# A change to a kernel

A Trainium2 kernel in Tile for eight cores. Each change is traced through the code before it is run; then its result is given, and at the end why.

## The inputs

From the reference program:

~~~python
kernel_name = 'mk_conv_preact_d2_conv_nchw384_c98793'
~~~

The reference program's inputs, by name, type and shape, before any split over the cores:

~~~text
x: bfloat16 [2, 384, 128, 128]
L0_conv_w_qkv: bfloat16 [1152, 384]
L0_conv_w_dw: bfloat16 [1152, 1, 3, 3]
L0_conv_w_proj: bfloat16 [384, 384]
L0_conv_temperature: bfloat16 [8, 1, 1]
L0_conv_a1: bfloat16 [1]
L0_conv_a2: bfloat16 [1]
L0_conv_a3: bfloat16 [1]
L0_conv_a4: bfloat16 [1]
L1_conv_fft_filter: bfloat16 [384, 8, 5]
L1_conv_w_in: bfloat16 [384, 384]
L1_conv_w_dw: bfloat16 [384, 1, 3, 3]
L1_conv_w_out: bfloat16 [384, 192]
~~~

## The kernel

This version passes the check below. Lines that stand in the diff are not repeated here, as marked.

~~~python
import numpy as np
from concourse import mybir, bass
from concourse.libnrt import PhysicalAddress, get_dma_mask_from_physical, logical_to_physical_core_id
from concourse.kernels.custom_comms.operand import DstId, remote_transfer
BF = mybir.dt.bfloat16
F32 = mybir.dt.float32
AF = mybir.ActivationFunctionType
OP = mybir.AluOpType
AX = mybir.AxisListType
GROUPS = [list(range(8))]
def input_shard_spec():
    return {}
def _consts():
    c = np.arange(384)
    g = (c[:, None] // 12 == c[None, :] // 12).astype(np.float32) / 48.0
    gm = g.reshape(3, 128, 384).transpose(1, 0, 2).copy()
    percore = np.zeros((8, 128, 4), np.float32)
    for r in range(8):
        percore[r, :, 0] = r // 4
        percore[r, :, 1] = 0.0 if r % 4 == 0 else 1.0
        percore[r, :, 2] = 0.0 if r % 4 == 3 else 1.0
    basis = []
    for v in (0, 4):
        for u in (0, 4):
            basis.append((u, v, 0, 64.0))
        for u in (1, 2, 3):
            basis += [(u, v, 0, 32.0), (u, v, 1, 32.0)]
    for v in (1, 2, 3):
        for u in range(8):
            basis += [(u, v, 0, 32.0), (u, v, 1, 32.0)]
    dft = np.zeros((128, 128), np.float32)
    sel = np.zeros((40, 128), np.float32)
    hh = np.arange(8)[:, None]
    ww = np.arange(8)[None, :]
    for i, (u, v, sn, nrm) in enumerate(basis):
        ang = 2 * np.pi * ((u * hh + v * ww) % 8) / 8
        phi = np.sin(ang) if sn else np.cos(ang)
        phi = np.where(np.abs(phi) < 1e-9, 0.0, phi)
        for pw in range(2):
            d = np.zeros((8, 16), np.float32)
            d[:, 8 * pw:8 * pw + 8] = phi
            dft[:, pw * 64 + i] = d.reshape(128)
            if v in (0, 4):
                sel[u * 5 + v, pw * 64 + i] += 0.5 / nrm
                sel[((8 - u) % 8) * 5 + v, pw * 64 + i] += 0.5 / nrm
            else:
                sel[u * 5 + v, pw * 64 + i] = 1.0 / nrm
    return gm, percore, dft, np.ascontiguousarray(dft.T), sel
def kernel(tc, ins, outs):
    nc = tc.nc
    x = ins["x"]
    out = outs[0]
    V, S, G, PE = nc.vector, nc.scalar, nc.gpsimd, nc.tensor
    pid = nc.partition_id()
    gm_np, pc_np, dft_np, idft_np, sel_np = _consts()
    gm_d = nc.inline_tensor(gm_np, name="gm_tab")
# ... lines 57 to 72 stand in the diff
            return PS.tile([128, 1024], BF, name="tr", tag="mm", bufs=6)
        def sm():
            return PS.tile([128, 512], F32, name="sm", tag="sm", bufs=1)
# ... lines 76 to 82 stand in the diff
        pc = P.tile([128, 4], F32, name="pc")
        dg = P.tile([128, 27, 128], BF, name="dg")
        xo = bufA[:, 0:3 * 34 * 128].rearrange("p (k h w) -> p k h w", k=3, h=34)
        h0 = (pid % 4) * 32
        bi = pid // 4
        xrow = x[bass.ds(bi, 1), :, :, :].rearrange("b c h w -> (b c) h w").rearrange("(k p) h w -> p k h w", p=128)
        for k in range(3):
# ... lines 90 to 113 stand in the diff
        nc.sync.dma_start(out=gm[:], in_=gm_d[:, :, :])
        nc.sync.dma_start(out=xo[:, :, 0:1, :], in_=xrow[:, :, bass.ds((h0 + 127) % 128, 1), :])
        nc.sync.dma_start(out=xo[:, :, 33:34, :], in_=xrow[:, :, bass.ds((h0 + 32) % 128, 1), :])
        nc.gpsimd.dma_start(out=s_d[:, :, :].rearrange("q m c -> (q m c)").rearrange("(a b) -> a b", a=85), in_=z)
# ... lines 118 to 139 stand in the diff
            S.activation(junk, src, AF.Square, accum_out=acc[:, k, 1:2])
            S.activation(junk, src, AF.Identity, accum_out=acc[:, k, 0:1])
            for i in range(5):
                V.bn_stats(out=bn[:, k, i, :], in_=xo[:, k, 1 + 4 * i:5 + 4 * i, :].rearrange("p h w -> p (h w)"))
            V.bn_aggr(out=bno[:, k, :], in_=bn[:, k, :, :].rearrange("p a b -> p (a b)"))
        sq1 = P.tile([128, 3], F32, name="sq1")
        V.tensor_tensor(out=sq1[:], in0=bno[:, :, 0], in1=bno[:, :, 0], op=OP.mult)
        V.tensor_tensor(out=bno[:, :, 1], in0=bno[:, :, 1], in1=sq1[:], op=OP.add)
        V.tensor_scalar(out=acc[:], in0=acc[:], scalar1=1.0 / 4096, scalar2=None, op0=OP.mult)
        V.scalar_tensor_tensor(out=st1[:], in0=bno[:], scalar=2560.0 / 4096, in1=acc[:], op0=OP.mult, op1=OP.add)
        warm = P.tile([128, 1], F32, name="warm")
        V.memset(warm[:], 1.0)
        S.activation(warm[:], warm[:], AF.Sqrt)
        def finish_stats(st, tag):
            sa = P.tile([128, 8, 6], F32, name="sa" + tag)
            with tc.collective(replica_groups=GROUPS, shared_outs=[sa[:]], sems=1) as cc:
                inc = cc.remote_dma_broadcast_einops(sa[:], st[:].rearrange("p a b -> p (a b)"), remote_sem=cc.sems[0], repeat="R p f -> S p R f")
                cc.wait_inc(cc.sems[0], inc, acquire=[sa[:]])
            ss = P.tile([128, 3, 2, 3], F32, name="ss" + tag)
            V.tensor_reduce(out=ss[:].rearrange("p k s b -> p b k s")[:, 0:2], in_=sa[:].rearrange("p (b q) (k s) -> p b k s q", b=2, k=3), axis=AX.X, op=OP.add)
            d = P.tile([128, 3, 2], F32, name="d" + tag)
            V.tensor_tensor(out=d[:], in0=ss[:, :, :, 1], in1=ss[:, :, :, 0], op=OP.subtract)
            V.scalar_tensor_tensor(out=ss[:, :, :, 2], in0=d[:], scalar=pc[:, 0:1], in1=ss[:, :, :, 0], op0=OP.mult, op1=OP.add)
            q = sm()
            for k2 in range(3):
                ks = [k for k in range(3) if abs(k - k2) <= 1]
                for k in ks:
                    PE.matmul(q[:, k2 * 6:k2 * 6 + 6], lhsT=gm[:, k, k2 * 128:(k2 + 1) * 128], rhs=ss[:, k].rearrange("p s b -> p (s b)"), start=(k == ks[0]), stop=(k == ks[-1]))
            mv = P.tile([128, 3, 2, 3], F32, name="mv" + tag)
            V.tensor_copy(out=mv[:].rearrange("p k s b -> p (k s b)"), in_=q[:, 0:18])
            r = P.tile([128, 3, 3], F32, name="r" + tag)
            V.tensor_tensor(out=r[:], in0=mv[:, :, 0, :], in1=mv[:, :, 0, :], op=OP.mult)
            V.tensor_tensor(out=r[:], in0=mv[:, :, 1, :], in1=r[:], op=OP.subtract)
            V.tensor_scalar(out=r[:], in0=r[:], scalar1=0.0, scalar2=1e-5, op0=OP.max, op1=OP.add)
            S.activation(r[:], r[:], AF.Sqrt)
            mf = P.tile([128, 3, 3], F32, name="mf" + tag)
            mh = P.tile([128, 3, 3, 2], BF, name="mh" + tag)
            V.tensor_scalar(out=mf[:], in0=mv[:, :, 0, :], scalar1=-1.0, scalar2=None, op0=OP.mult)
            V.tensor_copy(out=mh[:, :, :, 0], in_=mf[:])
            V.tensor_tensor(out=mh[:, :, :, 1], in0=mf[:], in1=mh[:, :, :, 0], op=OP.subtract)
# ... lines 180 to 195 stand in the diff
                for k in range(3):
# ... lines 197 to 224 stand in the diff
        def dwconv(q, src, j, ch, taps=range(9)):
            for tt in taps:
                dy, dx = tt // 3, tt % 3
                PE.matmul(q[:], lhsT=dg[:, j * 9 + tt, :], rhs=src[:, j, 4 * ch + dy:4 * ch + dy + 4, dx:dx + 128], start=(tt == taps[0]), stop=(tt == taps[-1]))
        def v_unit_pe(u):
            ch, j = u // 3, u % 3
            q = mm()
            dwconv(q, yv, j, ch)
            S.activation(v[:, j, ch * 512:(ch + 1) * 512], q[:], AF.Copy)
        def v_unit(u):
            ch, j = u // 3, u % 3
            q = mm()
            dwconv(q, yv, j, ch, range(9 - VM))
            prev = q[:].rearrange("p (h w) -> p h w", w=128)
            for tt in range(9 - VM, 9):
                dy, dx = tt // 3, tt % 3
                if tt == 8:
                    dst = v[:, j, ch * 512:(ch + 1) * 512].rearrange("p (h w) -> p h w", w=128)
                else:
                    da = P.tile([128, 4, 128], F32, name="da", bufs=3)
# ... lines 245 to 250 stand in the diff
        temp = P.tile([48, 1], F32, name="temp")
        av_r = P.tile([48, 4], BF, name="av_r")
        av = P.tile([48, 4], F32, name="av")
        ones = P.tile([96, 96], F32, name="ones")
        G.memset(ones[:], 1.0)
        dftm = P.tile([128, 2, 128], BF, name="dftm")
# ... lines 257 to 287 stand in the diff
            wo_r = W.tile([128, 3, 192], BF, name="wo_r")
            fl_r = W.tile([128, 3, 40], BF, name="fl_r")
            dwl_r = W.tile([128, 3, 9], BF, name="dwl_r")
            dff = W.tile([128, 2, 128], F32, name="dff")
            sel = W.tile([40, 128], F32, name="sel")
            flT = W.tile([40, 384], F32, name="flT")
            fl = ins["L1_conv_fft_filter"][:, :, :].rearrange("c u v -> c (u v)")
            w1dw = ins["L1_conv_w_dw"][:, :, :, :].rearrange("c o h w -> c (o h w)")
            dq = nc.gpsimd
            dq.dma_start(out=wp_r[:], in_=ins["L0_conv_w_proj"][:, bass.ds(pid * 48, 48)].rearrange("(j p) c -> p j c", p=128))
            dq.dma_start(out=tmpr[:], in_=ins["L0_conv_temperature"][bass.ds(pid, 1), :, :].rearrange("a b c -> a (b c)").broadcast_to([48, 1]))
            for i in range(4):
                dq.dma_start(out=av_r[:, i:i + 1], in_=ins["L0_conv_a%d" % (i + 1)][:].unsqueeze(0).broadcast_to([48, 1]))
            for (j, lo, hi) in PERM:
                p0 = 64 if lo == 320 else 0
                n = hi - lo
                dq.dma_start(out=wi_r[p0:p0 + n, j, :], in_=ins["L1_conv_w_in"][lo:hi, :])
                dq.dma_start(out=fl_r[p0:p0 + n, j, :], in_=fl[lo:hi, :])
                dq.dma_start(out=dwl_r[p0:p0 + n, j, :], in_=w1dw[lo:hi, :])
# ... lines 307 to 327 stand in the diff
            t = tp([(j * 128, wp_r[:, j, :], 128, 48) for j in range(3)])
            V.tensor_copy(out=wpT[:], in_=t[0:48, 0:384])
            S.activation(warm[:], warm[:], AF.Exp)
            gs = P.tile([96, 2, 96], F32, name="gs")
            for b in range(2):
                gq = PS.tile([96, 96], F32, name="gq", tag="gq", bufs=1)
# ... lines 334 to 343 stand in the diff
            id3 = identf[0:96, 0:96].unsqueeze(1).broadcast_to([96, 2, 96])
            dd = P.tile([96, 2, 96], F32, name="dd")
            n2 = P.tile([96, 2], F32, name="n2")
            V.tensor_tensor(out=dd[:], in0=gs[:], in1=id3, op=OP.mult)
            V.tensor_reduce(out=n2[:], in_=dd[:], axis=AX.X, op=OP.add)
            V.tensor_scalar(out=n2[:], in0=n2[:], scalar1=1e-24, scalar2=None, op0=OP.max)
            S.activation(n2[:], n2[:], AF.Sqrt)
            V.reciprocal(out=n2[:], in_=n2[:])
            V.tensor_tensor(out=dd[:], in0=id3, in1=n2[:].unsqueeze(2).broadcast_to([96, 2, 96]), op=OP.mult)
            rk = sm()
            PE.matmul(rk[0:96, 0:192], lhsT=ones[:], rhs=dd[:].rearrange("p b c -> p (b c)"), start=True, stop=True)
            at = P.tile([48, 2, 48], F32, name="at")
            wk = P.tile([48, 2, 48], F32, name="wk")
            top = P.tile([48, 2, 40], F32, name="top")
            for b in range(2):
                V.scalar_tensor_tensor(out=at[:, b], in0=gs[0:48, b, 48:96], scalar=n2[0:48, b:b + 1], in1=rk[0:48, b * 96 + 48:b * 96 + 96], op0=OP.mult, op1=OP.mult)
            V.tensor_scalar(out=at[:], in0=at[:], scalar1=temp[:], scalar2=None, op0=OP.mult)
            nm = P.tile([48, 2], F32, name="nm")
            ex = P.tile([48, 2, 48], F32, name="ex")
            for rnd in range(5):
                for b in range(2):
                    cur = at if rnd == 0 else wk
                    V.max(out=top[:, b, rnd * 8:rnd * 8 + 8], in_=cur[:, b])
                    if rnd < 4:
                        V.match_replace(out=wk[:, b], in_to_replace=top[:, b, rnd * 8:rnd * 8 + 8], in_values=cur[:, b], imm_value=-3.0e38)
                if rnd == 0:
                    V.tensor_scalar(out=nm[:], in0=top[:, :, 0], scalar1=-1.0, scalar2=None, op0=OP.mult)
                    for b in range(2):
                        S.activation(ex[:, b], at[:, b], AF.Exp, bias=nm[:, b:b + 1])
            em = P.tile([48, 2, 4, 48], F32, name="em")
            sv = P.tile([48, 2, 4], F32, name="sv")
            for b in range(2):
                for i, kk_ in enumerate([24, 32, 36, 38]):
                    V.scalar_tensor_tensor(out=em[:, b, i, :], in0=at[:, b], scalar=top[:, b, kk_ - 1:kk_], in1=ex[:, b], op0=OP.is_ge, op1=OP.mult)
            V.tensor_reduce(out=sv[:], in_=em[:], axis=AX.X, op=OP.add)
            V.reciprocal(out=sv[:], in_=sv[:])
            V.tensor_tensor(out=sv[:], in0=sv[:], in1=av[:].unsqueeze(1).broadcast_to([48, 2, 4]), op=OP.mult)
            pa = P.tile([48, 2, 48], F32, name="pa")
            for b in range(2):
                V.tensor_scalar(out=pa[:, b], in0=em[:, b, 0, :], scalar1=sv[:, b, 0:1], scalar2=None, op0=OP.mult)
                for i in range(1, 4):
                    V.scalar_tensor_tensor(out=(pb[:, b, :] if i == 3 else pa[:, b]), in0=em[:, b, i, :], scalar=sv[:, b, i:i + 1], in1=pa[:, b], op0=OP.mult, op1=OP.add)
                q = sm()
                PE.matmul(q[0:48, 0:384], lhsT=pb[:, b, :], rhs=wpT[:], start=True, stop=True)
                V.tensor_copy(out=mth[:, b, :], in_=q[0:48, 0:384])
            with tc.collective(replica_groups=GROUPS, shared_outs=[mt_d.ap()], sems=1) as cc:
                inc = cc.remote_dma_broadcast_einops(mt_d.ap(), mth[:], remote_sem=cc.sems[0], repeat="R d b o -> S b (R d) o")
                cc.wait_inc(cc.sems[0], inc, acquire=[mt_d.ap()])
            while units:
                v_unit_pe(units.pop(0))
            V.tensor_copy(out=dwl[:], in_=dwl_r[:])
            V.tensor_copy(out=f00[:], in_=fl_r[:, :, 0])
            G.tensor_copy(out=dftm[:], in_=dff[:])
            for k in range(3):
                t = tp([(j * 128, wi_r[:, j, k * 128:(k + 1) * 128], 128, 128) for j in range(3)])
                S.activation(wiT[:, k, :], t[:, 0:384], AF.Copy)
            t = tp([(j * 128, wo_r[:, j, 0:128], 128, 128) for j in range(3)])
            S.activation(woT[:, 0, :], t[:, 0:384], AF.Copy)
            t = tp([(j * 128, wo_r[:, j, 128:192], 128, 64) for j in range(3)])
            S.activation(woT[0:64, 1, :], t[0:64, 0:384], AF.Copy)
            t = tp([(j * 128, fl_r[:, j, :], 128, 40) for j in range(3)])
            S.activation(flT[:], t[0:40, 0:384], AF.Copy)
            q = mm()
            PE.matmul(q[:, 0:384], lhsT=sel[:], rhs=flT[:], start=True, stop=True)
            S.activation(ftab[:], q[:, 0:384], AF.Copy)
# ... lines 409 to 420 stand in the diff
                    for k in range(3):
                        PE.matmul(q[:], lhsT=mts[:, k, j * 128:(j + 1) * 128], rhs=v[:, k, (ch // 2) * 1024:(ch // 2 + 1) * 1024].rearrange("p (h a w) -> p a h w", h=8, a=8)[:, 4 * (ch % 2):4 * (ch % 2) + 4], start=(k == 0), stop=(k == 2))
                    xs_ = x1f[:, j, ch * 512:(ch + 1) * 512]
                    V.scalar_tensor_tensor(out=xs_, in0=q[:], scalar=1.0, in1=xs_, op0=OP.mult, op1=OP.add, accum_out=a1[:, 0, j, ch:ch + 1])
                    jk = L.tile([128, 512], BF, name="jk", bufs=2)
                    if ch > 2 and (ch * 3 + j) % 3 == 2:
                        V.scalar_tensor_tensor(out=jk[:], in0=xs_, scalar=1.0, in1=xs_, op0=OP.mult, op1=OP.mult, accum_out=a1[:, 1, j, ch:ch + 1])
                    else:
                        S.activation(jk[:], xs_, AF.Square, accum_out=a1[:, 1, j, ch:ch + 1])
            st2 = P.tile([128, 3, 2], F32, name="st2")
            V.tensor_reduce(out=st2[:].rearrange("p k s -> p s k"), in_=a1[:], axis=AX.X, op=OP.add)
            V.tensor_scalar(out=st2[:], in0=st2[:], scalar1=1.0 / 4096, scalar2=None, op0=OP.mult)
            r2, mh2 = finish_stats(st2, "2")
            S.activation(warm[:], warm[:], AF.Gelu)
            wis = P.tile([128, 3, 384], F16, name="wis")
            bi_ = P.tile([128, 3], F32, name="bi_")
            scale_w(wis, wiT, r2)
            bias_cols(bi_, wis, mh2)
            V.tensor_tensor(out=bi_[:], in0=bi_[:], in1=f00[:], op=OP.mult)
# ... lines 440 to 528 stand in the diff
~~~

## The check

Each version is built for the chip and then run in the instruction-level simulator with its race detector on. The run must end, and the outputs must be finite and agree with the reference within bounds. A version can fail by a data race, a semaphore race, a deadlock, NaN or inf, wrong values, a read of memory that it has not written, or a refusal by the build. The simulator fills memory that was never written with NaN and refuses most reads of bytes that still belong to an earlier tile. Tile gives a tile its slot at its first write; tiles of one tag take their slots in the order in which the code first writes them, while other ready work may be reordered; a deadlock over slots is found when the kernel is built.

## Change 1, to the kernel above

~~~diff
--- before.py
+++ after.py
@@ -57,16 +57,17 @@
     pc_d = nc.inline_tensor(pc_np, name="pc_tab")
     dft_d = nc.inline_tensor(np.stack([dft_np, idft_np], 1), name="dft_tab")
     sel_d = nc.inline_tensor(sel_np, name="sel_tab")
-    s_d = nc.dram_tensor("s_d", [4, 255, 72], BF, kind="Internal")
+    s_d = nc.dram_tensor("s_d", [6, 255, 48], BF, kind="Internal")
     mt_d = nc.dram_tensor("mt_d", [2, 384, 384], BF, kind="Internal")
     halo_d = nc.dram_tensor("halo_d", [8, 128, 768], BF, kind="Internal")
     F16 = mybir.dt.float16
-    VM = 4
+    VM = 5
     PERM = [(0, 0, 128), (1, 192, 320), (2, 128, 192), (2, 320, 384)]
     import contextlib
     with contextlib.ExitStack() as es:
         P = es.enter_context(tc.sbuf_pool(name="P", bufs=1))
-        PS = es.enter_context(tc.tile_pool(name="PS", bufs=1, space=bass.MemoryType.PSUM))
+        es1 = es.enter_context(contextlib.ExitStack())
+        PS = es1.enter_context(tc.tile_pool(name="PS", bufs=1, space=bass.MemoryType.PSUM))
         def mm():
             return PS.tile([128, 512], F32, name="mm", tag="mm", bufs=6)
         def mt(cols=1024):
@@ -76,7 +77,7 @@
         bufA = P.tile([128, 13260], BF, name="bufA")
         bufB = P.tile([128, 13260], BF, name="bufB")
         bufV = P.tile([128, 12288], BF, name="bufV")
-        bufY = P.tile([128, 12288], BF, name="bufY")
+        bufY = P.tile([128, 24576], BF, name="bufY")
         ident = P.tile([128, 128], BF, name="ident")
         identf = P.tile([128, 128], F32, name="identf")
         gm = P.tile([128, 3, 384], F32, name="gm")
@@ -90,24 +91,24 @@
             nc.sync.dma_start(out=xo[:, k, 1:33, :], in_=xrow[:, k, bass.ds(h0, 32), :])
         wq = ins["L0_conv_w_qkv"]
         wdw = ins["L0_conv_w_dw"][:, :, :, :].rearrange("c o h w -> c (o h w)")
-        wqkT = P.tile([128, 3, 96], BF, name="wqkT")
-        wvT = P.tile([128, 3, 384], BF, name="wvT")
+        wqkT = bufV[:, 5760:8064].rearrange("p (k c) -> p k c", k=3)
+        wvT = bufV[:, 8064:9216].rearrange("p (k c) -> p k c", k=3)
         wpT = P.tile([48, 384], BF, name="wpT")
         wiT = P.tile([128, 3, 384], BF, name="wiT")
         woT = P.tile([128, 2, 384], BF, name="woT")
         dwv = P.tile([128, 3, 9], F32, name="dwv")
         dwl = P.tile([128, 3, 9], F32, name="dwl")
         f00 = P.tile([128, 3], F32, name="f00")
-        wqk_r = bufY[0:96, 2688:3072]
-        wv_r = bufY[:, 1536:2688].rearrange("p (j c) -> p j c", j=3)
+        wqk_r = bufV[0:96, 0:3072].rearrange("p (h c) -> p h c", h=8)
+        wv_r = bufV[:, 3072:4224].rearrange("p (j c) -> p j c", j=3)
         dwv_r = P.tile([128, 3, 9], BF, name="dwv_r")
         V.memset(ident[:], 0.0)
         z = bufB[0:85, 0:864]
         V.memset(z, 0.0)
         G.affine_select(out=ident[:], in_=ident[:], pattern=[[-1, 128]], compare_op=OP.not_equal, fill=1.0, base=0, channel_multiplier=1)
         V.tensor_copy(out=identf[:], in_=ident[:])
-        nc.scalar.dma_start(out=wqk_r[0:48, :], in_=wq[bass.ds(pid * 48, 48), :])
-        nc.scalar.dma_start(out=wqk_r[48:96, :], in_=wq[bass.ds(pid * 48 + 384, 48), :])
+        for i in range(2):
+            nc.scalar.dma_start(out=wqk_r[48 * i:48 * i + 48], in_=wq[384 * i:384 * i + 384, :].rearrange("(h c) x -> c h x", c=48))
         nc.scalar.dma_start(out=wv_r, in_=wq[768:1152, :].rearrange("(j p) c -> p j c", p=128))
         nc.sync.dma_start(out=pc[:], in_=pc_d[bass.ds(pid, 1), :, :].rearrange("o p f -> (o p) f"))
         nc.sync.dma_start(out=dwv_r[:], in_=wdw[768:1152, :].rearrange("(j p) t -> p j t", p=128))
@@ -118,22 +119,23 @@
         with nc.allow_non_contiguous_dma(reason="tap scatter"):
             for t in range(3):
                 for half in range(2):
-                    src = wdw[bass.ds(pid * 48 + 384 * half, 48), :].rearrange("(q c) (d e) -> e q c d", q=2, e=3)[t]
-                    nc.gpsimd.dma_start(out=s_d[2 * half:2 * half + 2, 126 + t, :].rearrange("q (c d) -> q c d", d=3), in_=src)
+                    src = wdw[bass.ds(pid * 48 + 384 * half, 48), :].rearrange("(q c) (d e) -> e q c d", q=3, e=3)[t]
+                    nc.gpsimd.dma_start(out=s_d[3 * half:3 * half + 3, 126 + t, :].rearrange("q (c d) -> q c d", d=3), in_=src)
         def tp(srcs):
             t = mt()
             for (o, a, n, m) in srcs:
                 PE.transpose(t[0:m, o:o + n], a, ident[0:n, 0:n])
             return t
-        t = tp([(k * 96, wqk_r[:, k * 128:(k + 1) * 128], 96, 128) for k in range(3)])
-        V.tensor_copy(out=wqkT[:].rearrange("p a b -> p (a b)"), in_=t[:, 0:288])
+        for k in range(3):
+            t = tp([(h * 96, wqk_r[:, h, k * 128:(k + 1) * 128], 96, 128) for h in range(8)])
+            V.tensor_copy(out=wqkT[:, k, :], in_=t[:, 0:768])
         for k in range(3):
             t = tp([(j * 128, wv_r[:, j, k * 128:(k + 1) * 128], 128, 128) for j in range(3)])
             S.activation(wvT[:, k, :], t[:, 0:384], AF.Copy)
         st1 = P.tile([128, 3, 2], F32, name="st1")
         bn = P.tile([128, 3, 5, 6], F32, name="bn")
         bno = P.tile([128, 3, 2], F32, name="bno")
-        junk = bufY[:, 0:1536]
+        junk = bufV[:, 4224:5760]
         acc = P.tile([128, 3, 2], F32, name="acc")
         for k in range(3):
             src = xo[:, k, 21:33, :].rearrange("p h w -> p (h w)")
@@ -180,16 +182,26 @@
             V.reciprocal(out=r[:], in_=r[:])
             return r, mh
         r1, mh1 = finish_stats(st1, "1")
-        wqs = P.tile([128, 2, 3, 96], F16, name="wqs")
+        wqs = P.tile([128, 3, 768], F16, name="wqs")
         wvs = P.tile([128, 3, 384], F16, name="wvs")
-        bq = P.tile([128, 2, 96], F32, name="bq")
+        bq = P.tile([128, 768], F32, name="bq")
         bv = P.tile([128, 3], F32, name="bv")
-        mB = P.tile([128, 2, 3, 2, 128], BF, name="mB")
+        mB = P.tile([128, 3, 2, 128], BF, name="mB")
         def scale_w(dst, src, r):
             V.tensor_scalar(out=dst[:, 0, :], in0=src[:, 0, :], scalar1=r[:, 0, 2:3], scalar2=None, op0=OP.mult)
             S.activation(dst[:, 1, :], src[:, 1, :], AF.Copy, scale=r[:, 1, 2:3])
             V.tensor_scalar(out=dst[:, 2, :], in0=src[:, 2, :], scalar1=r[:, 2, 2:3], scalar2=None, op0=OP.mult)
+        scale_w(wqs, wqkT, r1)
+        V.tensor_copy(out=mB[:], in_=mh1[:, :, 2, :].unsqueeze(3).broadcast_to([128, 3, 2, 128]))
+        for half in range(2):
+            q = mm()
+            for k in range(3):
+                for i in range(2):
+                    PE.matmul(q[:, 0:384], lhsT=mB[:, k, i, :], rhs=wqs[:, k, half * 384:half * 384 + 384], start=(k == 0 and i == 0), stop=(k == 2 and i == 1))
+            S.activation(bq[:, half * 384:half * 384 + 384], q[:, 0:384], AF.Copy)
         scale_w(wvs, wvT, r1)
+        one = P.tile([128, 1], F32, name="one")
+        V.tensor_scalar(out=one[:], in0=r1[:, 0, 0:1], scalar1=0.0, scalar2=1.0, op0=OP.mult, op1=OP.add)
         def bias_cols(dst, ws, mh):
             q = sm()
             for j in range(3):
@@ -197,28 +209,24 @@
                     PE.matmul(q[:, 2 * j:2 * j + 2], lhsT=ws[:, k, j * 128:(j + 1) * 128], rhs=mh[:, k, 2, :], start=(k == 0), stop=(k == 2))
             V.tensor_reduce(out=dst[:], in_=q[:, 0:6].rearrange("p (j s) -> p j s", s=2), axis=AX.X, op=OP.add)
         bias_cols(bv, wvs, mh1)
-        for b in range(2):
-            for k in range(3):
-                V.tensor_scalar(out=wqs[:, b, k, :], in0=wqkT[:, k, :], scalar1=r1[:, k, b:b + 1], scalar2=None, op0=OP.mult)
-            V.tensor_copy(out=mB[:, b], in_=mh1[:, :, b, :].unsqueeze(3).broadcast_to([128, 3, 2, 128]))
-            q = sm()
-            for k in range(3):
-                for s in range(2):
-                    PE.matmul(q[:, 0:96], lhsT=mB[:, b, k, s, :], rhs=wqs[:, b, k, :], start=(k == 0 and s == 0), stop=(k == 2 and s == 1))
-            V.tensor_copy(out=bq[:, b, :], in_=q[:, 0:96])
+        ysh = bufY[:].rearrange("p (r q n) -> p r q n", r=8, q=4)
+        with tc.sbuf_pool(name="X", bufs=1) as X, tc.collective(replica_groups=GROUPS, shared_outs=[ysh], sems=1) as cc:
+            inc = 0
+            for ck in range(4):
+                snd = X.tile([128, 8, 8, 96], BF, name="snd", bufs=2)
+                for row in range(8):
+                    for half in range(2):
+                        q = mm()
+                        for k in range(3):
+                            PE.matmul(q[:, 0:384], lhsT=xo[:, k, 1 + 8 * ck + row, :], rhs=wqs[:, k, half * 384:half * 384 + 384], start=(k == 0), stop=(k == 2))
+                        V.tensor_tensor(out=snd[:, 4 * half:4 * half + 4, row, :], in0=q[:, 0:384].rearrange("p (r c) -> p r c", r=4), in1=bq[:, half * 384:half * 384 + 384].rearrange("p (r c) -> p r c", r=4), op=OP.add)
+                inc += cc.remote_dma_broadcast_einops(ysh[:, :, ck, :], snd[:].rearrange("p s h c -> p s (h c)"), remote_sem=cc.sems[0], rearrange="R p S n -> S p R n")
+            cc.wait_inc(cc.sems[0], inc, acquire=[ysh])
         yv = bufB[:].rearrange("p (k h w) -> p k h w", k=3, h=34)
         v = bufV[:].rearrange("p (k n) -> p k n", k=3)
         G.memset(yv[:, :, :, 0:1], 0.0)
         G.memset(yv[:, :, :, 129:130], 0.0)
-        for (r0, n) in [(0, 2)] + [(2 + 4 * i, 4) for i in range(8)]:
-            for j in range(3):
-                q = mm()
-                for k in range(3):
-                    PE.matmul(q[:, 0:n * 128], lhsT=wvs[:, k, j * 128:(j + 1) * 128], rhs=xo[:, k, r0:r0 + n, :].rearrange("p h w -> p (h w)"), start=(k == 0), stop=(k == 2))
-                S.activation(yv[:, j, r0:r0 + n, 1:129], q[:, 0:n * 128].rearrange("p (h w) -> p h w", w=128), AF.Identity, bias=bv[:, j:j + 1])
-        G.tensor_scalar(out=yv[:, :, 0, :], in0=yv[:, :, 0, :], scalar1=pc[:, 1:2], scalar2=None, op0=OP.mult)
-        G.tensor_scalar(out=yv[:, :, 33, :], in0=yv[:, :, 33, :], scalar1=pc[:, 2:3], scalar2=None, op0=OP.mult)
-        V.tensor_copy(out=dwv[:], in_=dwv_r[:])
+        V.tensor_scalar(out=dwv[:], in0=dwv_r[:], scalar1=one[:], scalar2=None, op0=OP.mult)
         for j in range(3):
             for tt in range(9):
                 G.tensor_scalar(out=dg[:, j * 9 + tt, :], in0=ident[:], scalar1=dwv[:, j, tt:tt + 1], scalar2=None, op0=OP.mult)
@@ -245,6 +253,19 @@
                     dst = da[:]
                 V.scalar_tensor_tensor(out=dst, in0=yv[:, j, 4 * ch + dy:4 * ch + dy + 4, dx:dx + 128], scalar=dwv[:, j, tt:tt + 1], in1=prev, op0=OP.mult, op1=OP.add)
                 prev = dst
+        units = list(range(24))
+        for g, (r0, n) in enumerate([(0, 2)] + [(2 + 4 * i, 4) for i in range(8)]):
+            for j in range(3):
+                q = mm()
+                for k in range(3):
+                    PE.matmul(q[:, 0:n * 128], lhsT=wvs[:, k, j * 128:(j + 1) * 128], rhs=xo[:, k, r0:r0 + n, :].rearrange("p h w -> p (h w)"), start=(k == 0), stop=(k == 2))
+                S.activation(yv[:, j, r0:r0 + n, 1:129], q[:, 0:n * 128].rearrange("p (h w) -> p h w", w=128), AF.Identity, bias=bv[:, j:j + 1])
+            if g == 0:
+                G.tensor_scalar(out=yv[:, :, 0, :], in0=yv[:, :, 0, :], scalar1=pc[:, 1:2], scalar2=None, op0=OP.mult)
+            if g == 8:
+                G.tensor_scalar(out=yv[:, :, 33, :], in0=yv[:, :, 33, :], scalar1=pc[:, 2:3], scalar2=None, op0=OP.mult)
+            if g >= 2:
+                v_unit(units.pop(0))
         pb = P.tile([48, 2, 48], BF, name="pb")
         mth = P.tile([48, 2, 384], BF, name="mth")
         tmpr = P.tile([48, 1], BF, name="tmpr")
@@ -257,31 +278,12 @@
         ftab = P.tile([128, 384], F32, name="ftab")
         with tc.sbuf_pool(name="Q", bufs=1) as Q, contextlib.ExitStack() as es2:
             def t_load(qd):
-                T = Q.tile([128, 128, 72], BF, name="T", bufs=2)
+                T = Q.tile([128, 128, 48], BF, name="T", bufs=2)
                 sap = s_d[:, :, :]
-                nc.sync.dma_start(out=T[:].rearrange("p a b -> p (a b)"), in_=bass.AP(sap.tensor, qd * 255 * 72, [[72, 128], [1, 128 * 72]]))
+                nc.sync.dma_start(out=T[:].rearrange("p a b -> p (a b)"), in_=bass.AP(sap.tensor, qd * 255 * 48, [[48, 128], [1, 128 * 48]]))
                 return T
-            yqs = [bufA[:, 0:12288].rearrange("p (h c) -> p h c", c=96), bufY[:].rearrange("p (h c) -> p h c", c=96)]
-            units = list(range(24))
-            Ts = []
-            with tc.sbuf_pool(name="X", bufs=1) as X:
-                for b in (1, 0):
-                    yq = yqs[b]
-                    for i in range(16):
-                        xs = X.tile([128, 3, 1024], BF, name="xs", bufs=3)
-                        nc.sync.dma_start(out=xs[:], in_=x[b, :, 8 * i:8 * i + 8, :].rearrange("(k p) h w -> p k (h w)", p=128))
-                        if (b, i) in ((1, 8), (0, 2)):
-                            Ts.append(t_load(len(Ts)))
-                        for half in range(2):
-                            q = mm()
-                            for rr in range(4):
-                                row = half * 4 + rr
-                                for k in range(3):
-                                    PE.matmul(q[:, rr * 96:(rr + 1) * 96], lhsT=xs[:, k, row * 128:(row + 1) * 128], rhs=wqs[:, b, k, :], start=(k == 0), stop=(k == 2))
-                            hh = 8 * i + 4 * half
-                            V.tensor_tensor(out=yq[:, hh:hh + 4, :], in0=q[:, 0:384].rearrange("p (r c) -> p r c", r=4), in1=bq[:, b, :].unsqueeze(1).broadcast_to([128, 4, 96]), op=OP.add)
-                        if i % 2 == 1 and len(units) > 6:
-                            v_unit(units.pop(0))
+            yqs = [bufY[:, b * 12288:(b + 1) * 12288].rearrange("p (h c) -> p h c", c=96) for b in range(2)]
+            Ts = [t_load(0), t_load(1)]
             W = es2.enter_context(tc.sbuf_pool(name="W", bufs=1))
             wp_r = W.tile([128, 3, 48], BF, name="wp_r")
             wi_r = W.tile([128, 3, 384], BF, name="wi_r")
@@ -307,21 +309,25 @@
             dq.dma_start(out=wo_r[:], in_=ins["L1_conv_w_out"][:, :].rearrange("(j p) c -> p j c", p=128))
             dq.dma_start(out=dff[:], in_=dft_d[:, :, :])
             dq.dma_start(out=sel[:], in_=sel_d[:, :])
-            for qd in range(4):
+            cnt = 0
+            for qd in range(6):
                 T = Ts[qd]
-                for b in (1, 0):
+                for b in range(2):
                     yq = yqs[b]
-                    for c4 in range(6):
+                    for c4 in range(4):
                         q = mm()
                         for cc_ in range(4):
                             c = c4 * 4 + cc_
-                            cg = qd * 24 + c
+                            cg = qd * 16 + c
                             o = cc_ * 128
                             PE.matmul(q[:, o:o + 128], lhsT=T[:, :, 3 * c + 1], rhs=yq[:, :, cg], start=True, stop=False)
                             PE.matmul(q[:, o + 1:o + 128], lhsT=T[:, :, 3 * c], rhs=yq[:, 0:127, cg], start=False, stop=False)
                             PE.matmul(q[:, o:o + 127], lhsT=T[:, :, 3 * c + 2], rhs=yq[:, 1:128, cg], start=False, stop=True)
-                        S.activation(yq[:, :, qd * 24 + c4 * 4:qd * 24 + c4 * 4 + 4].rearrange("p h c -> p c h"), q[:].rearrange("p (c h) -> p c h", c=4), AF.Copy)
-                if qd < 2:
+                        S.activation(yq[:, :, qd * 16 + c4 * 4:qd * 16 + c4 * 4 + 4].rearrange("p h c -> p c h"), q[:].rearrange("p (c h) -> p c h", c=4), AF.Copy)
+                        cnt += 1
+                        if cnt % 4 == 2 and len(units) > 4:
+                            v_unit(units.pop(0))
+                if qd < 4:
                     Ts.append(t_load(qd + 2))
             V.tensor_copy(out=temp[:], in_=tmpr[:])
             V.tensor_copy(out=av[:], in_=av_r[:])
@@ -334,10 +340,8 @@
                 for h in range(128):
                     PE.matmul(gq[:], lhsT=yqs[b][:, h, :], rhs=yqs[b][:, h, :], start=(h == 0), stop=(h == 127))
                 V.tensor_copy(out=gs[:, b, :], in_=gq[:])
-            xr = bufY[:].rearrange("p (k h w) -> p k h w", k=3, h=32)
-            for k in range(3):
-                nc.sync.dma_start(out=xr[:, k], in_=xrow[:, k, bass.ds(h0, 32), :])
-            x1 = bufA[:, 0:12288].rearrange("p (k r a h w) -> p k r a h w", k=3, r=4, a=8, h=8)
+            xr = xo[:, :, 1:33, :]
+            x1 = bufY[:, 0:12288].rearrange("p (k r a h w) -> p k r a h w", k=3, r=4, a=8, h=8)
             for pr in range(4):
                 for k in range(3):
                     G.tensor_copy(out=x1[:, k, pr], in_=xr[:, k, 8 * pr:8 * pr + 8, :].rearrange("p h (a w) -> p a h w", a=8))
@@ -409,12 +413,12 @@
             for j in range(3):
                 for tt in range(9):
                     G.tensor_scalar(out=dg[:, j * 9 + tt, :], in0=ident[:], scalar1=dwl[:, j, tt:tt + 1], scalar2=None, op0=OP.mult)
-        with tc.sbuf_pool(name="L", bufs=1) as L:
-            mts = L.tile([128, 3, 384], BF, name="mts")
+        with tc.sbuf_pool(name="L", bufs=1) as L, contextlib.ExitStack() as es3:
+            mts = P.tile([128, 3, 384], BF, name="mts")
             nc.sync.dma_start(out=mts[:], in_=mt_d[bass.ds(bi, 1), :, :].rearrange("b c o -> (b c) o").rearrange("(k p) o -> p k o", p=128))
             S.activation(warm[:], warm[:], AF.Sqrt)
             a1 = P.tile([128, 2, 3, 8], F32, name="a1")
-            x1f = bufA[:, 0:12288].rearrange("p (k n) -> p k n", k=3)
+            x1f = bufY[:, 0:12288].rearrange("p (k n) -> p k n", k=3)
             for ch in range(8):
                 for j in range(3):
                     q = mm()
@@ -440,89 +444,116 @@
             f = bufB[:].rearrange("p (k h w) -> p k h w", k=3, h=34)
             G.memset(f[:, :, :, 0:1], 0.0)
             G.memset(f[:, :, :, 129:130], 0.0)
-            def front(pr):
-                for half in range(2):
-                    qf = [mm() for _ in range(3)]
-                    for a in range(4):
-                        pcx = half * 4 + a
-                        q = PS.tile([128, 512], F32, name="q1", tag="mm", bufs=6)
+            es1.close()
+            PL = es3.enter_context(tc.tile_pool(name="PL", bufs=1, space=bass.MemoryType.PSUM))
+            def bank(tag):
+                return PL.tile([128, 512], F32, name=tag, tag=tag, bufs=2)
+            def front(prs):
+                pairs = [(pr, a) for pr in prs for a in range(8)]
+                tpxs, sps = {}, {}
+                for tick in range(len(pairs) + 8):
+                    if tick < len(pairs):
+                        pr, a = pairs[tick]
+                        q = bank("q1")
                         for k in range(3):
-                            PE.matmul(q[:, 0:384], lhsT=x1[:, k, pr, pcx].rearrange("p h w -> p (h w)"), rhs=wis[:, k, :], start=(k == 0), stop=(k == 2))
-                        tpx = L.tile([128, 384], BF, name="tpx", bufs=3)
+                            PE.matmul(q[:, 0:384], lhsT=x1[:, k, pr, a].rearrange("p h w -> p (h w)"), rhs=wis[:, k, :], start=(k == 0), stop=(k == 2))
+                        tpx = L.tile([128, 384], BF, name="tpx", bufs=4)
                         S.activation(tpx[:], q[:, 0:384], AF.Copy)
-                        q2 = mm()
-                        PE.matmul(q2[:, 0:384], lhsT=dftm[:, 0, :], rhs=tpx[:], start=True, stop=True)
-                        sp = L.tile([128, 384], BF, name="sp", bufs=3)
+                        tpxs[tick] = tpx
+                    p = tick - 2
+                    if 0 <= p < len(pairs):
+                        q2 = bank("q2")
+                        PE.matmul(q2[:, 0:384], lhsT=dftm[:, 0, :], rhs=tpxs.pop(p)[:], start=True, stop=True)
+                        sp = L.tile([128, 384], BF, name="sp", bufs=8)
                         V.tensor_tensor(out=sp[:], in0=q2[:, 0:384], in1=ftab[:], op=OP.mult)
-                        for j in range(3):
-                            PE.matmul(qf[j][:, a * 128:(a + 1) * 128], lhsT=sp[:, j * 128:(j + 1) * 128], rhs=dftm[:, 1, :], start=True, stop=True)
-                    for j in range(3):
+                        sps[p] = sp
+                    h, j = divmod(tick - 7, 4)
+                    if 0 <= h < len(pairs) // 4 and j < 3:
+                        qf = bank("qf")
+                        for a in range(4):
+                            PE.matmul(qf[:, a * 128:(a + 1) * 128], lhsT=sps[4 * h + a][:, j * 128:(j + 1) * 128], rhs=dftm[:, 1, :], start=True, stop=True)
+                        pr, half = pairs[4 * h][0], h % 2
                         dst = f[:, j, 1 + 8 * pr:9 + 8 * pr, 1 + 64 * half:65 + 64 * half].rearrange("p h (a w) -> p a h w", a=4)
-                        src = qf[j][:].rearrange("p (a h w) -> p a h w", a=4, h=8)
+                        src = qf[:].rearrange("p (a h w) -> p a h w", a=4, h=8)
                         if j % 2 == 0:
                             S.activation(dst, src, AF.Identity, bias=bi_[:, j:j + 1])
                         else:
                             V.tensor_scalar(out=dst, in0=src, scalar1=bi_[:, j:j + 1], scalar2=None, op0=OP.add)
-            def halo():
-                hb = P.tile([128, 3, 2, 128], BF, name="hb")
-                G.tensor_copy(out=hb[:, :, 0, :], in_=f[:, :, 1, 1:129])
-                G.tensor_copy(out=hb[:, :, 1, :], in_=f[:, :, 32, 1:129])
+                    yield
+            hb = L.tile([128, 3, 2, 128], BF, name="hb")
+            hr = L.tile([128, 3, 2, 128], BF, name="hr")
+            hv = halo_d[:, :, :].rearrange("r p (k s w) -> r p k s w", k=3, s=2)
+            def halo_send():
+                V.tensor_copy(out=hb[:, :, 0, :], in_=f[:, :, 1, 1:129])
+                V.tensor_copy(out=hb[:, :, 1, :], in_=f[:, :, 32, 1:129])
                 with tc.collective(replica_groups=GROUPS, shared_outs=[halo_d.ap()], sems=1) as cc:
                     inc = cc.remote_dma_broadcast_einops(halo_d.ap(), hb[:].rearrange("p k r w -> p (k r w)"), remote_sem=cc.sems[0], repeat="R p f -> S R p f")
                     cc.wait_inc(cc.sems[0], inc, acquire=[halo_d.ap()])
-                hr = P.tile([128, 3, 2, 128], BF, name="hr")
-                hv = halo_d[:, :, :].rearrange("r p (k s w) -> r p k s w", k=3, s=2)
-                nc.sync.dma_start(out=hr[:, :, 0, :], in_=hv[bass.ds((pid + 7) % 8, 1), :, :, 1, :].rearrange("r p k w -> (r p) k w"))
-                nc.sync.dma_start(out=hr[:, :, 1, :], in_=hv[bass.ds((pid + 1) % 8, 1), :, :, 0, :].rearrange("r p k w -> (r p) k w"))
-                G.tensor_scalar(out=f[:, :, 0, 1:129], in0=hr[:, :, 0, :], scalar1=pc[:, 1:2], scalar2=None, op0=OP.mult)
-                G.tensor_scalar(out=f[:, :, 33, 1:129], in0=hr[:, :, 1, :], scalar1=pc[:, 2:3], scalar2=None, op0=OP.mult)
-            front(0)
-            front(1)
-            rb3 = L.tile([128, 12288], BF, name="rb3")
-            rbs = [t_[:].rearrange("p (r n) -> p r n", r=8) for t_ in (bufV, bufY, rb3)]
+                nc.scalar.dma_start(out=hr[:, :, 0, :], in_=hv[bass.ds((pid + 7) % 8, 1), :, :, 1, :].rearrange("r p k w -> (r p) k w"))
+                nc.scalar.dma_start(out=hr[:, :, 1, :], in_=hv[bass.ds((pid + 1) % 8, 1), :, :, 0, :].rearrange("r p k w -> (r p) k w"))
+            def halo_take():
+                V.tensor_scalar(out=f[:, :, 0, 1:129], in0=hr[:, :, 0, :], scalar1=pc[:, 1:2], scalar2=None, op0=OP.mult)
+                V.tensor_scalar(out=f[:, :, 33, 1:129], in0=hr[:, :, 1, :], scalar1=pc[:, 2:3], scalar2=None, op0=OP.mult)
+            for _ in front([0, 1]):
+                pass
+            rbs = [t_.rearrange("p (r n) -> p r n", r=8) for t_ in (bufV[:], bufY[:, 12288:24576], bufA[:, 0:12288])]
             order = [1, 2, 3, 4, 5, 6, 0, 7]
+            rest = front([2, 3])
+            g0s, g1s, obs = {}, {}, {}
+            def advance(k):
+                for _ in range(k):
+                    next(rest, None)
+            def dwc(j, ch):
+                q = bank("dw")
+                dwconv(q, f, j, ch)
+                return q
+            def piece_out(n):
+                ch = order[n]
+                ob = L.tile([128, 3, 512], BF, name="ob", bufs=2)
+                obs[n] = ob
+                for j in range(3):
+                    q = bank("dw")
+                    PE.matmul(q[:], lhsT=woT[:, 0, j * 128:(j + 1) * 128], rhs=g0s[n][:], start=True, stop=False)
+                    PE.matmul(q[:], lhsT=woT[0:64, 1, j * 128:(j + 1) * 128], rhs=g1s[n][:], start=False, stop=True)
+                    V.tensor_tensor(out=ob[:, j, :].rearrange("p (h a w) -> p h a w", h=4, a=8), in0=q[:].rearrange("p (h a w) -> p h a w", h=4, a=8), in1=x1[:, j, ch // 2, :, 4 * (ch % 2):4 * (ch % 2) + 4, :].rearrange("p a h w -> p h a w"), op=OP.add)
+                    rb = rbs[n % 3]
+                    with tc.collective(replica_groups=GROUPS, shared_outs=[rb], sems=1, alternate_barrier_sems=True) as cc:
+                        for arm in tc.SwitchCoreId([mybir.EngineType.Pool, mybir.EngineType.SP], n=128):
+                            r = arm.logical % 8
+                            tgt = logical_to_physical_core_id(arm.logical - r, 0, trn_type="TRN2")
+                            def put(rr, src):
+                                b_, hh = rr // 4, (rr % 4) * 32 + 4 * ch
+                                nc.sync.dma_start(out=out[b_, :, hh:hh + 4, :].rearrange("(k p) h w -> p k (h w)", p=128), in_=src)
+                            if r != 0:
+                                pa_ = PhysicalAddress.from_phys(tgt)
+                                mask = get_dma_mask_from_physical(arm.pa.phys, tgt)
+                                cc.remote_dma_fused([remote_transfer(dst_ids=[DstId(rid=pa_.rid, pnc=pa_.pnc)], dma_engine_mask=mask, remote_sem=cc.sems[0].sem, src=obs[n][:].rearrange("p a b -> p (a b)"), dst=rb[:, r])])
+                            else:
+                                put(0, obs[n][:])
+                                cc.wait_entry_barrier(synchronizes=[rb])
+                                inc = sum(bin(get_dma_mask_from_physical(logical_to_physical_core_id(arm.logical + i, 0, trn_type="TRN2"), tgt)).count("1") for i in range(1, 8))
+                                cc.wait_inc(cc.sems[0], inc, acquire=[rb])
+                                for rr in range(1, 8):
+                                    put(rr, rb[:, rr].rearrange("p (k n) -> p k n", k=3))
             for n, ch in enumerate(order):
-                if ch == 2:
-                    front(2)
-                if ch == 3:
-                    front(3)
-                    halo()
-                g0 = L.tile([128, 512], BF, name="g0", bufs=2)
-                g1 = L.tile([64, 512], BF, name="g1", bufs=2)
-                ob = L.tile([128, 3, 512], BF, name="ob", bufs=2)
+                if n == 6:
+                    halo_take()
                 ge = L.tile([128, 512], BF, name="ge", bufs=2)
                 ge1 = L.tile([64, 512], BF, name="ge1", bufs=2)
-                qa = mm()
-                dwconv(qa, f, 0, ch)
-                qb = mm()
-                dwconv(qb, f, 1, ch)
-                qc = mm()
-                dwconv(qc, f, 2, ch)
+                g0s[n] = L.tile([128, 512], BF, name="g0", bufs=2)
+                g1s[n] = L.tile([64, 512], BF, name="g1", bufs=2)
+                qa = dwc(0, ch)
                 S.activation(ge[:], qa[:], AF.Gelu)
-                V.tensor_tensor(out=g0[:], in0=qb[:], in1=ge[:], op=OP.mult)
+                advance(4)
+                if n > 0:
+                    piece_out(n - 1)
+                qb = dwc(1, ch)
+                V.tensor_tensor(out=g0s[n][:], in0=qb[:], in1=ge[:], op=OP.mult)
+                advance(4)
+                qc = dwc(2, ch)
                 S.activation(ge1[:], qc[0:64, :], AF.Gelu)
-                V.tensor_tensor(out=g1[:], in0=qc[64:128, :], in1=ge1[:], op=OP.mult)
-                for j in range(3):
-                    q = mm()
-                    PE.matmul(q[:], lhsT=woT[:, 0, j * 128:(j + 1) * 128], rhs=g0[:], start=True, stop=False)
-                    PE.matmul(q[:], lhsT=woT[0:64, 1, j * 128:(j + 1) * 128], rhs=g1[:], start=False, stop=True)
-                    V.tensor_tensor(out=ob[:, j, :].rearrange("p (h a w) -> p h a w", h=4, a=8), in0=q[:].rearrange("p (h a w) -> p h a w", h=4, a=8), in1=x1[:, j, ch // 2, :, 4 * (ch % 2):4 * (ch % 2) + 4, :].rearrange("p a h w -> p h a w"), op=OP.add)
-                rb = rbs[n % 3]
-                with tc.collective(replica_groups=GROUPS, shared_outs=[rb], sems=1, alternate_barrier_sems=True) as cc:
-                    for arm in tc.SwitchCoreId([mybir.EngineType.Pool, mybir.EngineType.SP], n=128):
-                        r = arm.logical % 8
-                        tgt = logical_to_physical_core_id(arm.logical - r, 0, trn_type="TRN2")
-                        def put(rr, src):
-                            b_, hh = rr // 4, (rr % 4) * 32 + 4 * ch
-                            nc.sync.dma_start(out=out[b_, :, hh:hh + 4, :].rearrange("(k p) h w -> p k (h w)", p=128), in_=src)
-                        if r != 0:
-                            pa_ = PhysicalAddress.from_phys(tgt)
-                            mask = get_dma_mask_from_physical(arm.pa.phys, tgt)
-                            cc.remote_dma_fused([remote_transfer(dst_ids=[DstId(rid=pa_.rid, pnc=pa_.pnc)], dma_engine_mask=mask, remote_sem=cc.sems[0].sem, src=ob[:].rearrange("p a b -> p (a b)"), dst=rb[:, r])])
-                        else:
-                            put(0, ob[:])
-                            cc.wait_entry_barrier(synchronizes=[rb])
-                            inc = sum(bin(get_dma_mask_from_physical(logical_to_physical_core_id(arm.logical + i, 0, trn_type="TRN2"), tgt)).count("1") for i in range(1, 8))
-                            cc.wait_inc(cc.sems[0], inc, acquire=[rb])
-                            for rr in range(1, 8):
-                                put(rr, rb[:, rr].rearrange("p (k n) -> p k n", k=3))
+                V.tensor_tensor(out=g1s[n][:], in0=qc[64:128, :], in1=ge1[:], op=OP.mult)
+                advance(4)
+                if n == 1:
+                    halo_send()
+            piece_out(7)
~~~

### Trace

1. Hunks in order.
 - `s_d` becomes [6,255,48]; `VM` 5; PSUM pool moves under `es1`.
 - `bufY` doubles to 24576 columns.
 - `wqkT`, `wvT`, `wqk_r`, `wv_r` and `junk` move into `bufV`; q/k weights are loaded for all eight heads.
 - The tap scatter goes to three groups per half; the transposes become 8 per k.
 - `wqs`, `bq`, `mB` are reshaped; `one` is new.
 - A new collective sends q/k pixels into `ysh` over `bufY`.
 - `v_unit` now runs inside the value-projection loop.
 - `T` is [128,128,48], six quads; `x1` moves to `bufY`, `xr` to `xo`.
 - `mts` moves to `P`; PSUM pool `PL` has tags q1, q2, qf, dw with two bufs each.
 - `front` becomes a generator; `halo_send`, `halo_take` and `piece_out` replace the old tail, and `rbs` uses parts of `bufV`, `bufY`, `bufA`.

2. `s_d` size: 6·255·48 = 73440 elements, and `z` is 85·864 = 73440. The zero fill still covers all of it. The scatter writes `s_d[3 * half:3 * half + 3, 126 + t, :]` with 48 channels split q=3, c=16, so 16·3 = 48 columns. `t_load` reads from offset qd·12240, step 48 per partition, run 6144: the last element is 127·48+6143 = 12239, in bounds.

3. `bufV` regions: `wqk_r` 0:3072, `wv_r` 3072:4224, `junk` 4224:5760, `wqkT` 5760:8064 (3·768 = 2304), `wvT` 8064:9216. They are disjoint. Does `v` over `bufV` overwrite `wvT` before its use? `scale_w(wvs, wvT, r1)` comes ahead of the first `v_unit` in trace order, on the same tile, so Tile's WAR tracking holds the write.

4. Transposes: h·96+96 ≤ 768 columns of a 1024-column bf16 bank, 2 KiB. Input 96 partitions × 128 columns gives [128,96]. `t[:, 0:768]` is fully written. Columns are head·96 + half·48 + c, since `wqk_r[48 * i:48 * i + 48]` is loaded `(h c) x -> c h x`. The DMA's SBUF side leads with partition c, as the Trainium skill's DMA page demands.

5. `bq`: `mB[:, k, i, :]` is the mean replicated 128 times, multiplied by `wqs` 384 columns, 12 matmuls in two groups of 6, one bank each. `mh1[:, :, 2, :]` has the own-batch statistic, matching `scale_w`'s `r[:, k, 2:3]`. This fits, because each core now projects only its own rows.

6. The q/k exchange. For ck=0, row=0, half=0 the lhsT is `xo[:, k, 1, :]`, 128 pixels; the result goes to `snd[:, 0:4, 0, :]`. Row 7 half 1 finishes `snd`. ck=3 uses rows 25 to 32, the last interior row. All 8·8·96 elements are written before the send. The destination is `ysh[:, R, ck, :]`, 768 elements, and R·3072+ck·768 gives row 32·(R mod 4)+8·ck of batch R//4. `yqs[b]` cuts at 12288·b with c=96, so it agrees. `inc` sums four sends into one `wait_inc` on one semaphore, for the full total; that wait cannot pass early on a partial count.

7. Slots: `snd` bufs=2, third trip waits for the first send's source reads, which Tile tracks. Nothing the sends need waits for a later snd, so no cycle shows.

8. Value loop: at g=2, `yv` rows up to 9 are filled (r0=6, n=4) and `v_unit(0)` has ch=0, rows 0 to 5. At g=8 seven units are popped (0 to 6); unit 6 is ch=2, rows 8 to 13. Rows are present. Row 33 masking at g=8 precedes ch=7. `dg` is built before. `da` and `prev` are unchanged in form. Units go on to 4 left, then `v_unit_pe` drains them.

9. SBUF at the Q and W stage. Big buffers: 26520·2+24576+49152 = 126768. gm 4608, dg 6912, wqs 4608, wvs 2304, bq 3072, wiT 2304, woT 1536, mB 1536, ident and identf 768, wpT 768, mth 768, da 6144, ftab 1536, dftm 512, ones 384, gs 768, dd 768, at/wk/ex/pa 1536, top 320, em 1536, pb 192: 42880, so 169648. Add mts 2304, wis 2304 and small tiles near 2.5 KB: about 176.8 KB. Q adds 24576, W about 7.2 KB: about 208.5 KB in units of 1000, against about 208 KiB. The margin is around 4.4 KB. The `L` stage is lower: ob 6144, jk 2048, tpx 3072, sp 6144, hb and hr 3072, ge/ge1/g0/g1 8192, total 28672.

10. PSUM: `PS` is 6+1+1 = 8 banks; `es1.close()` precedes `PL`, 4·2 = 8. No `mm()` or `sm()` is called after it in the printed lines.

11. `front`: tick 0 makes tpx 0; p=0 at tick 2; h=0 runs at ticks 7, 8, 9 for j=0, 1, 2. At tick 9, p=7 is first written while sps 0 to 3 are still read: eight slots hold 0 to 7. sp 8 comes at tick 10 after j=2. For 16 pairs the last qf is h=3 at ticks 19 to 21, below 24. `rest` advances 12 per n, so it ends with n=1, before `halo_send`. n=2 (ch 3) reads rows 12 to 17, and row 17 is then present. `halo_take` precedes ch 0 and 7.

12. `piece_out(0)`, called at n=1. Indents: the `def` body stands at 16 columns, `for j in range(3):` at 16, `q = bank("dw")` at 20. `rb = rbs[n % 3]` and `with tc.collective(replica_groups=GROUPS, shared_outs=[rb], ...` stand also at 20. So is the send within the j loop? In the earlier version both were at 16, level with `for j`; now they share the level of `V.tensor_tensor(out=ob[:, j, :]...`. The collective runs for every j.

13. Trip j=0, n=0: `ob` is a new tile [128,3,512]; only `ob[:, 0, :]` is written. Then core 0 runs `put(0, obs[n][:])`, reading all 1536 columns, and others send `src=obs[n][:].rearrange("p a b -> p (a b)")`, likewise 1536. Does anything write `ob[:, 1:3, :]` earlier? The only writer is the add at j=1 and j=2, later in the code; Tile orders a read after earlier writes only. Columns 512 to 1535 therefore hold either never-written bytes or bytes of a tile of the closed Q, X or W pools, over whose space `L` stands. It happens on each core on every schedule.

14. Trip j=2 would send a full tile and rewrite `out`, so final values might have come right; the early reads remain. For n=2 the slot holds the tile of n=0 and the same partial read takes stale bytes. The 24 collectives have matched increments per trip; no separate fault is seen there.

15. Weighing: the transposition, exchange, halo order and PSUM count close. The space margin is thin but seems positive. The certain fault is the collective inside the j loop, whose first trip reads two thirds of `ob` unwritten. The likely report is a read of unwritten or foreign bytes; NaN travelling through `out` is the second reading, and a build refusal over space the third.

Verdict before the run: it reads memory that it has not written, or goes out of bounds (chance of passing: 4 in 100).

### Result

The version read memory that it had not written, or went out of bounds.

~~~text
concourse.bass_interp.WorkerFailure: Worker process crashed during simulation: 1 (exit code 1), 2 (exit code 1), 3 (exit code 1), 4 (exit code 1), 5 (exit code 1), 6 (exit code 1), 7 (exit code 1), 8 (exit code 1)
Worker 1 raised RuntimeError: Attempt to read data for sbuf tensor ob_2984 (id: 263) accessed memory that's potentially conflicting with
- wp_r_921 (line 288, id: 84)
- wi_r_922 (line 289, id: 85)
- T_1516 (line 281, id: 127)
~~~

## Trying a fix

Steps 12 and 13 found this fault: `ob_2984` (id 263) is sent by worker 1 while columns 512 to 1535 are unwritten. Those bytes still belong to `wp_r_921` (id 84), `wi_r_922` (id 85) and `T_1516` (id 127), from closed pools W and Q.

~~~diff
--- before.py
+++ after.py
@@ -517,4 +517,6 @@
                     PE.matmul(q[:], lhsT=woT[0:64, 1, j * 128:(j + 1) * 128], rhs=g1s[n][:], start=False, stop=True)
                     V.tensor_tensor(out=ob[:, j, :].rearrange("p (h a w) -> p h a w", h=4, a=8), in0=q[:].rearrange("p (h a w) -> p h a w", h=4, a=8), in1=x1[:, j, ch // 2, :, 4 * (ch % 2):4 * (ch % 2) + 4, :].rearrange("p a h w -> p h a w"), op=OP.add)
+                    if j < 2:
+                        continue
                     rb = rbs[n % 3]
                     with tc.collective(replica_groups=GROUPS, shared_outs=[rb], sems=1, alternate_barrier_sems=True) as cc:
~~~

Only the trip j=2 now reaches the collective, after all three adds have filled `ob`, so both the send and `put(0, ...)` read 1536 written columns. The collectives drop from 24 to 8, alike on every core, one per piece. No space is added. The remaining risk is a fault that the early crash hid in the later pieces, such as the halo exchange, the reuse of `rb` or the final values; the trace found none there. Chance of passing: 77 in 100.

The patched version passed the check.

The run confirms that one whole-tile send per `ob`, after the add for j=2, removes the fault. It does not test the hunks singly, and the patched version was not run on a chip. The patch cures the fault and gives up nothing of the change. The try's "sent by worker 1" is a guess: the workers are numbered 1 to 8 but r is 0 to 7, so the read may be the r=0 arm's `put`.

## Why change 1 failed

The deciding rule is the checker's: it refuses most reads of bytes that still belong to an earlier tile, and `ob` stood over such bytes with two thirds unwritten. Before the change the block stood level with `for j in range(3):`, so all three adds came ahead of the one collective.

On a chip the early reads would carry stale bytes, but the j=2 trip stores the full tile to the same rows of `out` afterwards. Whether these stores land in order was not run, so lasting harm is unclear.

The trace in hindsight. Steps 12 and 13 decided it. Step 9 has a false entry, "mth 768": `mth` is [48, 2, 384] in bf16, 1536 bytes per partition, so its sum of 42880 is 768 short and the margin smaller than it says. Its claim that the `L` stage is lower holds: 28672 is less than `T` and `W` together, about 31.7 KB. Step 8 has a false count, "Units go on to 4 left": 7 of the 24 units are popped in the value loop, and `cnt` runs to 48, so `cnt % 4 == 2` holds 12 times and 5 units are left for `v_unit_pe`. Step 5 calls `mB` the mean, but `mf` takes it times -1.0 and `mh` splits it, so `mB` holds the two bf16 parts of the negated mean. Nothing in the verdict rests on that or on either number, since `while units` drains whatever is left and the version was built and simulated, which settles the space doubt. The pass of the patched version agrees with what steps 5 to 11 conclude about the exchange, the halo order and the PSUM count.

To carry over. When a loop over slices of one tile feeds a whole-tile send, check by indent and condition that the send runs only once every slice it reads has been written, whether it stands after the loop or, as in the patch, in its last trip. Check this above all where a block has been moved into a new function.
